# A change to a kernel

A Trainium2 kernel in raw Bass. Each change is traced through the code before it is run; then its result is given, and at the end why.

## The inputs

The reference program's inputs, by name, type and shape:

~~~text
L0_attn_hidden_states: float32 [2, 1024, 256]
L0_attn_Wq: float32 [2048, 256]
L0_attn_Wk: float32 [512, 256]
L0_attn_Wv: float32 [512, 256]
L0_attn_Wo: float32 [256, 2048]
L0_ffn_gate_w: float32 [64, 256]
L0_ffn_w_gate_up: float32 [64, 352, 256]
L0_ffn_w_down: float32 [64, 256, 176]
L0_ffn_ws_gate_up: float32 [704, 256]
L0_ffn_ws_down: float32 [256, 352]
~~~

## The kernel

This version passes the check below. Parts that the changes do not touch are left out, as marked.

~~~python
from contextlib import ExitStack
import numpy as np
import concourse.bass as bass
from concourse import mybir
F32 = mybir.dt.float32
F32R = mybir.dt.float32r
BF16 = mybir.dt.bfloat16
I32 = mybir.dt.int32
U32 = mybir.dt.uint32
ALU = mybir.AluOpType
ACT = mybir.ActivationFunctionType
AX = mybir.AxisListType
P = 128
B, S, H = 2, 1024, 256
T = B * S
HK = H // P
NH, NKV, HD = 16, 4, 128
GROUP = NH // NKV
HALF = S // 2
TILES = T // P
BT = S // P
WCOLS = (GROUP + 2) * HD
# ... lines 23 to 37 stand in the diff
MASKED = -1.0e30
KV_ROUND = 2
ROUNDS = B * NKV // KV_ROUND
# ... lines 41 to 83 left out
def attention(nc, dram, resid, consts):
    with ExitStack() as ctx:
        def sb(name, shape, dt=F32):
            return ctx.enter_context(nc.sbuf_tensor(name, shape, dt))
        def sem(name):
            return ctx.enter_context(nc.semaphore(name))
# ... lines 90 to 92 left out
        x_hi, x_lo = sb("x_hi", [P, HK, S], F32R), sb("x_lo", [P, HK, S], F32R)
# ... lines 94 to 101 left out
        turned = pair_of("turned", [P, HALF], F32)
# ... lines 103 to 106 left out
        empty = sb("empty", [P, ROW])
# ... lines 108 to 110 left out
        pt_ps = [ctx.enter_context(nc.psum_tensor(f"pt{i}", [P, 512], F32)) for i in range(2)]
        o_ps = ctx.enter_context(nc.psum_tensor("o_ps", [P, 512], F32))
        proj_ps = ctx.enter_context(nc.psum_tensor("proj_ps", [P, 512], F32))
        tables_in, resid_in = sem("tables_in"), sem("resid_in")
        x_in, w_in, wo_in, empty_out = sem("x_in"), sem("w_in"), sem("wo_in"), sem("empty_out")
        consts_made, const_step = sem("consts_made"), sem("const_step")
        x_hi_made, x_split = sem("x_hi_made"), sem("x_split")
# ... lines 118 to 142 left out
        def _(sp):
            sp.dma_start(cos[:], dram["cos"]).then_inc(tables_in, 16)
            sp.dma_start(sin[:], dram["sin"]).then_inc(tables_in, 16)
            def body(k, first, last):
# ... lines 147 to 150 left out
                for n in range(FIRST, FIRST + STEPS):
                    i = at(SPLIT_X, n)
                    if runs(i, SPLITS, first, last):
                        sp.wait_ge(x_split, now(k, SPLITS, i))
                        sp.dma_start(x_raw[:], dram["xT"][bass.ds(batch_of(k + i // SPLITS), 1), i % 2]
                                     .rearrange("o p k t -> (o p) k t")).then_inc(x_in, 16)
# ... lines 157 to 165 left out
                                     .rearrange("o p h c -> (o p) h c")).then_inc(wo_in, 16)
                    if first and n == FIRST + STEPS - 1:
                        sp.dma_start(resid[:], dram["x"].rearrange("(i p) c -> p i c", p=P)).then_inc(resid_in, 16)
# ... lines 169 to 175 stand in the diff
            sp.wait_ge(resid_in, 16)
        @block.gpsimd
        def _(pool):
            pool.sem_inc(x_split, SPLITS)
            pool.sem_inc(w_split, SPLITS)
            pool.sem_inc(wo_split, SPLITS)
            for s in (sin_made, turn_made, turn_split):
                pool.sem_inc(s, len(ROPES))
            pool.memset(ident[:], 0.0).then_inc(const_step, 1)
            pool.memset(causal[:], 0.0).then_inc(const_step, 1)
            pool.memset(empty[:], 0.0).then_inc(const_step, 1)
# ... lines 187 to 368 left out
        def _(pe):
# ... lines 370 to 381 left out
            def body(k, first, last):
# ... lines 383 to 428 left out
                for n in range(FIRST, FIRST + STEPS):
# ... lines 430 to 456 left out
                    if runs(j, PAIRS, first, last):
# ... lines 458 to 463 left out
                        for t in (range(count // 2) if n % 2 == 0 else range(count // 2, count)):
                            q0 = P if t == count - 1 else 0
                            qs = slice(q0, 2 * P)
                            mm = products(o_ps[:, qs], (v_hi[u][:, t, :], v_lo[u][:, t, :]),
                                          (pt_hi[j % 2][:, t, qs], pt_lo[j % 2][:, t, qs]), t == 0, t == count - 1)
                        if n % 2 == 1:
                            mm.then_inc(o_summed, 1)
                    use = fill_at(n)
# ... lines 472 to 477 stand in the diff
            return ctx.enter_context(nc.sbuf_tensor(name, shape, dt))
        def sem(name):
            return ctx.enter_context(nc.semaphore(name))
# ... lines 481 to 487 stand in the diff
        top_id = sb("top_id", [P, TILES, 8])
        shifted, exp_all = sb("shifted", [P, TILES, E]), sb("exp_all", [P, TILES, E])
        exp_top = sb("exp_top", [P, TILES, TOPK])
# ... lines 491 to 494 left out
        before, ones = sb("before", [P, P], BF16), sb("ones", [P, P], BF16)
        counts, counts_int = sb("counts", [P, E]), sb("counts_int", [P, E], I32)
        blocks, blocks_to, first_row = sb("blocks", [P, E]), sb("blocks_to", [P, E]), sb("first_row", [P, E])
        one_row = sb("one_row", [P, E])
        slot_of = sb("slot_of", [P, TILES, E])
# ... lines 500 to 513 stand in the diff
        moments_made, deviation_made, normed = sem("moments_made"), sem("deviation_made"), sem("normed")
        xt_turned, xt_made, logits_made = sem("xt_turned"), sem("xt_made"), sem("logits_made")
# ... lines 516 to 541 stand in the diff
            pool.memset(ones[:], 1.0).then_inc(const_step, 1)
            pool.memset(one_row[:], 1.0).then_inc(const_step, 1)
            pool.memset(goes_with[:], 1.0).then_inc(const_step, 1)
# ... lines 545 to 551 left out
            pool.iota(goes_with[:, :, :, 0], [[P, TILES], [T, WAYS]], base=0, channel_multiplier=1,
                      allow_small_or_imprecise_dtypes=True).then_inc(const_step, 1)
# ... lines 554 to 586 stand in the diff
            def then(ins):
                steps[0] += 1
                ins.then_inc(dve_step, 1)
                dve.wait_ge(dve_step, steps[0])
# ... lines 591 to 596 left out
            dve.tensor_scalar(deviation[:], moments[:, :, 1], EPS_LN, None, ALU.add).then_inc(moments_made, 1)
            dve.wait_ge(deviation_made, 1)
# ... lines 599 to 611 left out
            dve.tensor_tensor(exp_top[:], top[:, :, 0:TOPK], top[:, :, 0:1].broadcast_to([P, TILES, TOPK]),
                              ALU.subtract).then_inc(shifted_made, 1)
            dve.wait_ge(shifted_made, 1)
# ... lines 615 to 623 left out
            dve.sem_inc(mask_made, 1)
            dve.wait_ge(places_made, 1)
            then(dve.tensor_scalar(counts[:], counts_ps[:, 0:E], float(BLK - 1), None, ALU.add))
# ... lines 627 to 633 stand in the diff
            then(dve.tensor_tensor(slot_of[:], places_ps[:].rearrange("p (i e) -> p i e", e=E),
                                   first_row[:].unsqueeze(1).broadcast_to([P, TILES, E]), ALU.add))
# ... lines 636 to 638 left out
            dve.tensor_copy(slots_int[:], slots[:]).then_inc(slots_made, 1)
            dve.wait_ge(exps_made, 2)
            dve.tensor_reduce(sum_all[:], exp_all[:], AX.X, ALU.add)
            then(dve.tensor_reduce(sum_top[:], exp_top[:], AX.X, ALU.add))
            then(dve.scalar_tensor_tensor(out=sum_top[:], in0=sum_all[:], scalar=EPS_TOPK, in1=sum_top[:],
                                          op0=ALU.mult, op1=ALU.add))
# ... lines 645 to 665 stand in the diff
                    pe.wait_ge(xt_made, i - 1)
                for k in range(HK):
                    mm = nc.tensor.transpose(xt_ps[i % 2][:, k * P:(k + 1) * P], resid[:, i, k * P:(k + 1) * P], ident[:])
                mm.then_inc(xt_turned, 1)
            turn(0)
            for i in range(TILES):
                if i + 1 < TILES:
# ... lines 673 to 679 stand in the diff
            pe.wait_ge(consts_set, 1)
            picks = mask[:, (TOPK - 1) % 2]
            for i in range(TILES):
                mm = nc.tensor.matmul(counts_ps[:, 0:E], ones[:], picks[:, i, :], start=(i == 0), stop=(i == TILES - 1))
            mm.then_inc(places_made, 1)
            for i in range(TILES):
                out = places_ps[:, i * E:(i + 1) * E]
                mm = nc.tensor.matmul(out, before[:], picks[:, i, :], start=True, stop=(i == 0))
# ... lines 688 to 724 stand in the diff
        parts_in = [sem(f"parts_in{i}") for i in range(RING)]
        parts_used, dve_step = sem("parts_used"), sem("dve_step2")
        variance_made, deviation_made, normed, out_done = sem("variance_made"), sem("deviation_made"), sem("normed2"), sem("out_done")
        block = ctx.enter_context(nc.Block())
# ... lines 729 to 772 stand in the diff
                    pool.indirect_dma_start(
# ... lines 774 to 914 stand in the diff
    angle = np.concatenate([angle, angle], axis=-1).T
    sin = np.sin(angle) * HD ** -0.25
# ... lines 917 to 920 left out
        resid = ctx.enter_context(nc.sbuf_tensor("resid", [P, TILES, H], F32))
        consts = {"ident": ctx.enter_context(nc.sbuf_tensor("ident", [P, P], F32)),
                  "table": ctx.enter_context(nc.sbuf_tensor("table", [1, P + 1], I32))}
# ... lines 924 to 926 left out
def kernel(**inputs):
    import concourse.bacc as bacc
    from concourse.bass_utils import run_bass_kernel_spmd
    def given(name):
        return np.asarray(inputs[f"L0_{name}"])
    x = given("attn_hidden_states").reshape(T, H)
    cos, sin = rope_tables()
    qkv = np.concatenate([given("attn_Wq").reshape(NKV, GROUP * HD, H), given("attn_Wk").reshape(NKV, HD, H),
                          given("attn_Wv").reshape(NKV, HD, H)], axis=1)
    shared_up = given("ffn_ws_gate_up").reshape(2, SHARED, FFN, H).transpose(1, 0, 2, 3).reshape(SHARED, 2 * FFN, H)
# ... lines 937 to 944 stand in the diff
        "cos": cos, "sin": sin,
# ... lines 946 to 952 stand in the diff
    nc = bacc.Bacc("TRN2", target_bir_lowering=False, num_devices=1)
    dram = {k[3:]: nc.dram_tensor(k, v.shape, F32, kind="ExternalInput").ap() for k, v in arrays.items()}
# ... lines 955 to 961 stand in the diff
    return got.results[0]["out"]
~~~

## The check

Each version is built for the chip and then run in the instruction-level simulator with its race detector on. The run must end, and the outputs must be finite and agree with the reference within bounds. A version can fail by a data race, a semaphore race, a deadlock, NaN or inf, wrong values, a read of memory that it has not written, or a refusal by the build. The simulator fills memory that was never written with NaN and refuses most reads of bytes that still belong to an earlier tile.

## Change 1, to the kernel above

~~~diff
--- before.py
+++ after.py
@@ -23,15 +23,17 @@
 EPS_LN = 1e-5
 E, TOPK, FFN = 64, 6, 176
 SHARED = 2
-WAYS = TOPK + SHARED
+WAYS = TOPK
 TAIL = FFN - P
 UP_AT = 64
 GCOLS = 2 * P + UP_AT + TAIL
 BLK = 256
 SUB = BLK // P
-SHARED_BLOCKS = SHARED * T // BLK
-MAX_BLOCKS = SHARED_BLOCKS + T * TOPK // BLK + E - 1
-ROWS = (MAX_BLOCKS + 1) * BLK
+UNITS = SHARED * T // BLK
+MAX_BLOCKS = T * TOPK // BLK + E - 1
+LIST_BLOCKS = MAX_BLOCKS + 3
+ROWS = LIST_BLOCKS * BLK
+EMPTY_ROWS = 8
 ROW = H + 2
 SKIP = 1.0e6
 EPS_TOPK = 1e-20
@@ -169,7 +171,7 @@
                         sp.wait_ge(consts_made, 2)
                     if not first and n % 8 == 0:
                         sp.dma_start(dram["empty"][bass.ds(k * 8 + (n // 8 - 1), 1)].rearrange("o p r c -> (o p) r c"),
-                                     empty[:].unsqueeze(1).broadcast_to([P, 7, ROW])).then_inc(empty_out, 16)
+                                     empty[0:LIST_BLOCKS, :].unsqueeze(1).broadcast_to([LIST_BLOCKS, EMPTY_ROWS, ROW])).then_inc(empty_out, 16)
             run_rounds(sp, body)
             sp.wait_ge(empty_out, 16 * 8 * ROUNDS)
             sp.wait_ge(tables_in, 32)
@@ -472,6 +474,8 @@
                     if use and runs(use[1], per(use[0]), first, last):
                         fill(n, *use)
             run_rounds(pe, body)
+def done(n, back=0):
+    return n + 4 - back
 def routing(nc, dram, resid, consts):
     with ExitStack() as ctx:
         def sb(name, shape, dt=F32):
@@ -481,7 +485,7 @@
         ident = consts["ident"]
         stats, moments = sb("stats", [P, TILES, 6]), sb("moments", [P, TILES, 2])
         deviation, inv_dev = sb("deviation", [P, TILES]), sb("inv_dev", [P, TILES])
-        xt = sb("xt", [P, 2, HK, P])
+        xt = sb("xt", [P, HK, T])
         gate = sb("gate", [P, HK, E])
         logits = sb("logits", [P, TILES, E])
         top, top_at = sb("top", [P, TILES, 8]), sb("top_at", [P, TILES, 8], U32)
@@ -500,14 +504,20 @@
         product = sb("product", [P, TILES, E])
         slots, slots_int = sb("slots", [P, TILES, TOPK]), sb("slots_int", [P, TILES, TOPK], I32)
         goes_with = sb("goes_with", [P, TILES, WAYS, 2])
-        rows = sb("rows", [P, 2, WAYS, ROW])
+        rows = sb("rows", [P, TILES, WAYS, ROW])
         block_id = sb("block_id", [P, 1])
-        started, owner, owner_int = sb("started", [P, E]), sb("owner", [P, 2]), sb("owner_int", [P, 1], I32)
-        pairs, pairs_int = sb("pairs", [P, 1]), sb("pairs_int", [P, 1], I32)
+        started, owner, owner_int = sb("started", [P, E]), sb("owner", [P, 1]), sb("owner_int", [P, 1], I32)
+        triples, triples_int = sb("triples", [P, 1]), sb("triples_int", [P, 1], I32)
+        up_w, down_w = sb("shared_up", [P, SHARED, HK, GCOLS]), sb("shared_down", [P, SHARED, 2, H])
+        silu = [sb(f"shared_silu{i}", [P, 2, BLK]) for i in range(2)]
+        hidden = [sb(f"shared_hidden{i}", [P, 2, BLK]) for i in range(4)]
         logits_ps = ctx.enter_context(nc.psum_tensor("logits_ps", [P, TILES * E], F32))
         places_ps = ctx.enter_context(nc.psum_tensor("places_ps", [P, TILES * E], F32))
         xt_ps = [ctx.enter_context(nc.psum_tensor(f"xt_ps{i}", [P, 512], F32)) for i in range(2)]
         counts_ps = ctx.enter_context(nc.psum_tensor("counts_ps", [P, 512], F32))
+        gate_up_ps = [logits_ps[:, 512 * i:512 * (i + 1)] for i in range(2)]
+        tail_ps = xt_ps
+        y_ps = [places_ps[:, 512 * i:512 * (i + 1)] for i in range(2)]
         gate_in, table_out, table_in = sem("gate_in"), sem("table_out"), sem("table_in")
         consts_set, const_step, iotas = sem("consts_set"), sem("const_step"), sem("iotas")
         dve_step = sem("dve_step")
@@ -516,26 +526,23 @@
         shifted_made, exps_made = sem("shifted_made"), sem("exps_made")
         mask_made, places_made = sem("mask_made"), sem("places_made")
         slots_made, weights_made, table_made = sem("slots_made"), sem("weights_made"), sem("table_made")
-        rows_filled, rows_ready = sem("rows_filled"), sem("rows_ready")
-        sent = [sem(f"sent{i}") for i in range(2)]
-        shared_sent = [sem(f"shared_sent{i}") for i in range(2)]
+        rows_filled, rows_ready, sent = sem("rows_filled"), sem("rows_ready"), sem("sent")
+        shared_in = sem("shared_in")
+        gated, silu_made, hidden_made = sem("shared_gated"), sem("shared_silu_made"), sem("shared_hidden_made")
+        downed, added = sem("shared_downed"), sem("shared_added")
         block = ctx.enter_context(nc.Block())
-        shared_rows = dram["rows"][0:SHARED * T, :].rearrange("(s i p) c -> i s p c", s=SHARED, p=P)
         @block.sync
         def _(sp):
             sp.dma_start(gate[:], dram["gate"]).then_inc(gate_in, 16)
+            sp.dma_start(up_w[:], dram["shared_up"]).then_inc(shared_in, 16)
+            sp.dma_start(down_w[:, :, 0, :], dram["shared_down"]).then_inc(shared_in, 16)
+            sp.dma_start(down_w[0:TAIL, :, 1, :], dram["shared_down_tail"]).then_inc(shared_in, 16)
             sp.wait_ge(table_made, 1)
             sp.dma_start(dram["table"][0:P, :], owner_int[:]).then_inc(table_out, 16)
-            sp.dma_start(dram["table"][P:P + 1, :], pairs_int[0:1, :]).then_inc(table_out, 16)
+            sp.dma_start(dram["table"][P:P + 1, :], triples_int[0:1, :]).then_inc(table_out, 16)
             sp.wait_ge(table_out, 32)
             sp.dma_start(consts["table"][:], dram["table"].rearrange("r c -> c r")).then_inc(table_in, 16)
-            for i in range(TILES):
-                sp.wait_ge(rows_ready, i + 1)
-                for s in range(SHARED):
-                    sp.dma_start(shared_rows[i, s], rows[:, i % 2, TOPK + s, :]).then_inc(shared_sent[i % 2], 16)
             sp.wait_ge(table_in, 16)
-            for i in range(2):
-                sp.wait_ge(shared_sent[i], 16 * SHARED * TILES // 2)
         @block.gpsimd
         def _(pool):
             pool.memset(before[:], 1.0).then_inc(const_step, 1)
@@ -554,33 +561,37 @@
             pool.wait_ge(const_step, 8)
             pool.sem_inc(consts_set, 1)
             pool.wait_ge(slots_made, 1)
+            pool.wait_ge(rows_ready, 1)
             for i in range(TILES):
-                pool.wait_ge(rows_ready, i + 1)
                 for j in range(TOPK):
                     pool.indirect_dma_start(
                         out=dram["rows"], out_offset=bass.IndirectOffsetOnAxis(ap=slots_int[:, i, j:j + 1], axis=0),
-                        in_=rows[:, i % 2, j, :], in_offset=None, bounds_check=ROWS - 1,
-                        oob_is_err=False).then_inc(sent[i % 2], 16)
-            for i in range(2):
-                pool.wait_ge(sent[i], 16 * TOPK * TILES // 2)
+                        in_=rows[:, i, j, :], in_offset=None, bounds_check=ROWS - 1,
+                        oob_is_err=False).then_inc(sent, 16)
+            pool.wait_ge(sent, 16 * TOPK * TILES)
         @block.scalar
         def _(act):
             act.wait_ge(moments_made, 1)
             act.activation(deviation[:], deviation[:], ACT.Sqrt).then_inc(deviation_made, 1)
             for i in range(TILES):
                 act.wait_ge(xt_turned, i + 1)
-                if i >= 2:
-                    act.wait_ge(logits_made, i - 1)
-                act.activation(xt[:, i % 2].rearrange("p k t -> p (k t)"), xt_ps[i % 2][:, 0:H], ACT.Copy).then_inc(xt_made, 1)
-            act.wait_ge(shifted_made, 1)
-            act.activation(exp_all[:], shifted[:], ACT.Exp).then_inc(exps_made, 1)
-            act.activation(exp_top[:], exp_top[:], ACT.Exp).then_inc(exps_made, 1)
+                act.activation(xt[:, :, i * P:(i + 1) * P], xt_ps[i % 2][:, 0:H].rearrange("p (k t) -> p k t", k=HK),
+                               ACT.Copy).then_inc(xt_made, 1)
             for i in range(TILES):
-                if i >= 2:
-                    act.wait_ge(sent[i % 2], 16 * TOPK * (i // 2))
-                    act.wait_ge(shared_sent[i % 2], 16 * SHARED * (i // 2))
-                act.activation(rows[:, i % 2, :, 0:H], resid[:, i, :].unsqueeze(1).broadcast_to([P, WAYS, H]),
+                act.activation(rows[:, i, :, 0:H], resid[:, i, :].unsqueeze(1).broadcast_to([P, WAYS, H]),
                                ACT.Copy).then_inc(rows_filled, 1)
+                if i == TILES // 2:
+                    act.wait_ge(shifted_made, 1)
+                    act.activation(exp_all[:], shifted[:], ACT.Exp).then_inc(exps_made, 1)
+                    act.activation(exp_top[:], exp_top[:], ACT.Exp).then_inc(exps_made, 1)
+            act.sem_inc(silu_made, 3)
+            with act.Fori(0, UNITS // 4) as q:
+                for u in range(4):
+                    n = 4 * q + u
+                    act.wait_ge(gated, done(n))
+                    act.wait_ge(hidden_made, done(n, 2))
+                    nc.scalar.activation(silu[u % 2][:, 0, :], gate_up_ps[u % 2][:, 0:BLK], ACT.Silu)
+                    nc.scalar.activation(silu[u % 2][0:TAIL, 1, :], tail_ps[u % 2][0:TAIL, 0:BLK], ACT.Silu).then_inc(silu_made, 1)
         @block.vector
         def _(dve):
             steps = [0]
@@ -627,7 +638,7 @@
             then(dve.tensor_copy(counts_int[:], counts[:]))
             then(dve.tensor_scalar(counts_int[:], counts_int[:], BLK.bit_length() - 1, None, ALU.logical_shift_right))
             then(dve.tensor_copy(blocks[:], counts_int[:]))
-            then(dve.tensor_tensor_scan(blocks_to[:], one_row[:], blocks[:], float(SHARED_BLOCKS), ALU.mult, ALU.add))
+            then(dve.tensor_tensor_scan(blocks_to[:], one_row[:], blocks[:], 0.0, ALU.mult, ALU.add))
             then(dve.tensor_tensor(started[:], blocks_to[:], blocks[:], ALU.subtract))
             then(dve.tensor_scalar(first_row[:], started[:], float(BLK), None, ALU.mult))
             dve.wait_ge(places_made, 2)
@@ -645,21 +656,46 @@
             then(dve.reciprocal(sum_top[:], sum_top[:]))
             then(dve.tensor_tensor(goes_with[:, :, 0:TOPK, 1], exp_top[:],
                                    sum_top[:].unsqueeze(2).broadcast_to([P, TILES, TOPK]), ALU.mult))
-            for i in range(TILES):
-                dve.wait_ge(rows_filled, i + 1)
-                dve.tensor_copy(rows[:, i % 2, :, H:ROW], goes_with[:, i]).then_inc(rows_ready, 1)
-                if i == 0:
-                    then(dve.tensor_scalar(started[:], started[:], block_id[:], None, ALU.is_le))
-                    then(dve.tensor_reduce(owner[:, 0:1], started[:], AX.X, ALU.add))
-                    then(dve.tensor_scalar(owner[:, 1:2], block_id[:], float(SHARED_BLOCKS // SHARED), None, ALU.is_ge))
-                    then(dve.tensor_tensor(owner[:, 0:1], owner[:, 0:1], owner[:, 1:2], ALU.add))
-                    then(dve.tensor_copy(owner_int[:], owner[:, 0:1]))
-                    then(dve.tensor_copy(pairs_int[:], blocks_to[:, E - 1:E]))
-                    dve.tensor_scalar(pairs_int[:], pairs_int[:], 1, None,
-                                      ALU.logical_shift_right).then_inc(table_made, 1)
+            dve.wait_ge(rows_filled, TILES)
+            dve.tensor_copy(rows[:, :, :, H:ROW], goes_with[:]).then_inc(rows_ready, 1)
+            then(dve.tensor_scalar(started[:], started[:], block_id[:], None, ALU.is_le))
+            then(dve.tensor_reduce(owner[:], started[:], AX.X, ALU.add))
+            then(dve.tensor_scalar(owner[:], owner[:], 1.0, None, ALU.subtract))
+            then(dve.tensor_copy(owner_int[:], owner[:]))
+            then(dve.tensor_scalar(triples[:], blocks_to[:, E - 1:E], 171.0, 171.0, ALU.mult, ALU.add))
+            then(dve.tensor_copy(triples_int[:], triples[:]))
+            dve.tensor_scalar(triples_int[:], triples_int[:], 9, None,
+                              ALU.logical_shift_right).then_inc(table_made, 1)
+            dve.sem_inc(hidden_made, 3)
+            dve.sem_inc(added, 3)
+            def hide(first, u):
+                n, chunk = first + u, first // 2 + u // 2
+                dve.wait_ge(silu_made, done(n))
+                dve.wait_ge(downed, done(chunk, 2))
+                dve.tensor_tensor(hidden[u % 4][:, 0, :], silu[u % 2][:, 0, :], gate_up_ps[u % 2][:, BLK:2 * BLK], ALU.mult)
+                dve.tensor_tensor(hidden[u % 4][0:TAIL, 1, :], silu[u % 2][0:TAIL, 1, :],
+                                  tail_ps[u % 2][UP_AT:UP_AT + TAIL, 0:BLK], ALU.mult).then_inc(hidden_made, 1)
+            def add(first, u):
+                chunk = first // 2 + u // 2
+                dve.wait_ge(downed, done(chunk))
+                tok = resid[:].rearrange("p i c -> p (i c)")[:, bass.ds(chunk * (2 * H), 2 * H)]
+                dve.tensor_tensor(tok, y_ps[u // 2 % 2], tok, ALU.add).then_inc(added, 1)
+            hide(0, 0)
+            hide(0, 1)
+            with dve.Fori(0, UNITS // 4 - 1) as q:
+                for u in (2, 4):
+                    hide(4 * q, u)
+                    hide(4 * q, u + 1)
+                    add(4 * q, u - 2)
+            hide(UNITS - 4, 2)
+            hide(UNITS - 4, 3)
+            add(UNITS - 4, 0)
+            add(UNITS - 4, 2)
         @block.tensor
         def _(pe):
             pe.wait_ge(gate_in, 16)
+            pe.sem_inc(gated, 3)
+            pe.sem_inc(downed, 3)
             def turn(i):
                 pe.wait_ge(normed, i + 1)
                 if i >= 2:
@@ -673,7 +709,7 @@
                     turn(i + 1)
                 pe.wait_ge(xt_made, i + 1)
                 for k in range(HK):
-                    mm = nc.tensor.matmul(logits_ps[:, i * E:(i + 1) * E], xt[:, i % 2, k, :], gate[:, k, :],
+                    mm = nc.tensor.matmul(logits_ps[:, i * E:(i + 1) * E], xt[:, k, i * P:(i + 1) * P], gate[:, k, :],
                                           start=(k == 0), stop=(k == HK - 1))
                 mm.then_inc(logits_made, 1)
             pe.wait_ge(mask_made, 1)
@@ -688,37 +724,67 @@
                 for k in range(i):
                     mm = nc.tensor.matmul(out, ones[:], picks[:, k, :], start=False, stop=(k == i - 1))
             mm.then_inc(places_made, 1)
-def done(n, back=0):
-    return n + 3 - back
+            def gate_up(first, u):
+                n = first + u
+                pe.wait_ge(hidden_made, done(n, 2))
+                for out, c, z in ((gate_up_ps[u % 2][:, 0:BLK], 0, P), (gate_up_ps[u % 2][:, BLK:2 * BLK], P, 2 * P),
+                                  (tail_ps[u % 2][0:GCOLS - 2 * P, 0:BLK], 2 * P, GCOLS)):
+                    for k in range(HK):
+                        mm = nc.tensor.matmul(out, up_w[:, u % 2, k, c:z], xt[:, k, bass.ds((first // 2 + u // 2) * BLK, BLK)],
+                                              start=(k == 0), stop=(k == HK - 1))
+                mm.then_inc(gated, 1)
+            def down(first, u):
+                chunk = first // 2 + u // 2
+                pe.wait_ge(hidden_made, done(first + u + 1))
+                pe.wait_ge(added, done(chunk, 2))
+                for t in range(SUB):
+                    tok = slice(t * P, (t + 1) * P)
+                    out = y_ps[u // 2 % 2][:, t * H:(t + 1) * H]
+                    for v in range(SHARED):
+                        part = hidden[(u + v) % 4]
+                        nc.tensor.matmul(out, part[:, 0, tok], down_w[:, v, 0, :], start=(v == 0), stop=False)
+                        mm = nc.tensor.matmul(out, part[0:TAIL, 1, tok], down_w[0:TAIL, v, 1, :],
+                                              start=False, stop=(v == SHARED - 1))
+                mm.then_inc(downed, 1)
+            pe.wait_ge(shared_in, 48)
+            gate_up(0, 0)
+            gate_up(0, 1)
+            pe.wait_ge(slots_made, 1)
+            with pe.Fori(0, UNITS // 4 - 1) as q:
+                for u in (2, 4):
+                    gate_up(4 * q, u)
+                    gate_up(4 * q, u + 1)
+                    down(4 * q, u - 2)
+            gate_up(UNITS - 4, 2)
+            gate_up(UNITS - 4, 3)
+            down(UNITS - 4, 0)
+            down(UNITS - 4, 2)
 def experts(nc, dram, resid, consts, out):
     with ExitStack() as ctx:
         def sb(name, shape, dt=F32):
             return ctx.enter_context(nc.sbuf_tensor(name, shape, dt))
         def sem(name):
             return ctx.enter_context(nc.semaphore(name))
-        def both(name):
-            return [sem(f"{name}{i}") for i in range(2)]
+        def three(name, shape, dt=F32):
+            return [sb(f"{name}{i}", shape, dt) for i in range(3)]
         ident, table = consts["ident"], consts["table"]
-        up_w = [sb(f"up_w{i}", [P, HK, GCOLS]) for i in range(2)]
-        down_w = [sb(f"down_w{i}", [P, 2, H]) for i in range(2)]
-        x_in = [sb(f"x_in{i}", [P, SUB, ROW]) for i in range(2)]
-        xt = [sb(f"xt{i}", [P, HK, BLK]) for i in range(2)]
-        silu = [sb(f"silu{i}", [P, 2, BLK]) for i in range(2)]
-        hidden = [sb(f"hidden{i}", [P, 2, BLK]) for i in range(2)]
-        y_sb = [sb(f"y_sb{i}", [P, SUB, H]) for i in range(2)]
-        dest = [sb(f"dest{i}", [P, SUB], I32) for i in range(2)]
-        goes_with = sb("goes_with_all", [P, MAX_BLOCKS + 1, SUB, 2])
-        RING = 4
+        up_raw, up_hi, up_lo = three("up_raw", [P, HK, GCOLS]), three("up_hi", [P, HK, GCOLS], F32R), three("up_lo", [P, HK, GCOLS], F32R)
+        down_w, x_in = three("down_w", [P, 2, H]), three("x_in", [P, SUB, ROW])
+        x_hi, x_lo = three("xt_hi", [P, HK, BLK], F32R), three("xt_lo", [P, HK, BLK], F32R)
+        silu, hidden = three("silu", [P, 2, BLK]), three("hidden", [P, 2, BLK])
+        y_sb, dest, weight = three("y_sb", [P, SUB, H]), three("dest", [P, SUB], I32), three("weight", [P, SUB])
+        RING, GROUP_TILES = 4, 4
         parts = [sb(f"parts{i}", [P, WAYS, H]) for i in range(RING)]
         total = sb("total", [P, 2, H])
         stats, moments = sb("stats2", [P, TILES, 6]), sb("moments2", [P, TILES, 2])
         deviation, inv_dev = sb("deviation2", [P, TILES]), sb("inv_dev2", [P, TILES])
-        xt_ps = ctx.enter_context(nc.psum_tensor("x_ps", [P, 512], F32))
-        gate_up_ps = [ctx.enter_context(nc.psum_tensor(f"gate_up{i}", [P, 512], F32)) for i in range(2)]
-        tail_ps = [ctx.enter_context(nc.psum_tensor(f"tail{i}", [P, 512], F32)) for i in range(2)]
-        y_ps = [ctx.enter_context(nc.psum_tensor(f"y{i}", [P, 512], F32)) for i in range(2)]
-        up_in, down_in, rows_in, y_out = both("up_in"), both("down_in"), both("rows_in"), both("y_out")
-        x_turned, xt_made, goes_made = sem("x_turned"), sem("xt_made"), sem("goes_made")
+        x_ps = ctx.enter_context(nc.psum_tensor("x_ps", [P, 512], F32))
+        gate_up_ps = [ctx.enter_context(nc.psum_tensor(f"gate_up{i}", [P, 512], F32)) for i in range(3)]
+        tail_ps = [ctx.enter_context(nc.psum_tensor(f"tail{i}", [P, 512], F32)) for i in range(3)]
+        y_ps = ctx.enter_context(nc.psum_tensor("y_ps", [P, 512], F32))
+        up_in, down_in, rows_in, y_out = ([sem(f"{name}{i}") for i in range(3)] for name in ("up_in", "down_in", "rows_in", "y_out"))
+        x_turned, x_hi_made, x_split, noted = sem("x_turned"), sem("xt_hi_made"), sem("xt_split"), sem("noted")
+        up_hi_made, up_split = sem("up_hi_made"), [sem(f"up_split{k}") for k in range(HK)]
         gated, silu_made, hidden_made = sem("gated"), sem("silu_made"), sem("hidden_made")
         downed, y_made, y_sent = sem("downed"), sem("y_made"), sem("y_sent")
         send_begun, all_sent = sem("send_begun"), sem("all_sent")
@@ -729,44 +795,69 @@
         row_blocks = dram["rows"].rearrange("(n p s) c -> n p s c", p=P, s=SUB)
         results = dram["results"].rearrange("(j i p) c -> i p j c", j=WAYS, p=P)
         out_tiles = out.rearrange("b (i p) c -> (b i) p c", p=P)
-        def pairs_of(eng):
-            return eng.value_load(table[0:1, P:P + 1], min_val=SHARED_BLOCKS // 2, max_val=MAX_BLOCKS // 2)
+        def triples_of(eng):
+            return eng.value_load(table[0:1, P:P + 1], min_val=T * TOPK // BLK // 3, max_val=(MAX_BLOCKS + 1) // 3)
+        def block_of(i, u):
+            return 3 * i + u, u % 3, i + u // 3 + 1
+        def store(sp, g):
+            sp.wait_ge(normed, GROUP_TILES * (g + 1))
+            tiles = slice(g * GROUP_TILES, (g + 1) * GROUP_TILES)
+            sp.dma_start(out_tiles[tiles].rearrange("i p c -> p i c"), resid[:, tiles, :]).then_inc(out_done, 16)
         @block.sync
         def _(sp):
-            def load_rows(n, buf, count):
-                sp.wait_ge(x_turned, done(n, 2))
-                sp.wait_ge(goes_made, done(n, 2))
+            def expert_of(n):
+                return sp.value_load(table[0:1, bass.ds(n, 1)], min_val=0, max_val=E - 1)
+            def load_rows(i, u):
+                n, buf, _ = block_of(i, u)
+                sp.wait_ge(x_turned, done(n, 3))
+                sp.wait_ge(noted, done(n, 3))
                 sp.dma_start(x_in[buf][:], row_blocks[bass.ds(n, 1)].rearrange("o p s c -> (o p) s c")).then_inc(rows_in[buf], 16)
-            def load_weights(n, buf):
-                e = sp.value_load(table[0:1, bass.ds(n, 1)], min_val=0, max_val=E + SHARED - 1)
-                sp.wait_ge(gated, done(n, 2))
-                sp.dma_start(up_w[buf][:], dram["up"][bass.ds(e, 1)].rearrange("o p k c -> (o p) k c")).then_inc(up_in[buf], 16)
-                sp.wait_ge(downed, done(n, 2))
+            def load_up(i, u):
+                n, buf, _ = block_of(i, u)
+                e = expert_of(n)
+                for k in range(HK):
+                    sp.wait_ge(up_split[k], done(n, 3))
+                sp.dma_start(up_raw[buf][:], dram["up"][bass.ds(e, 1)].rearrange("o p k c -> (o p) k c")).then_inc(up_in[buf], 16)
+            def load_down(i, u):
+                n, buf, _ = block_of(i, u)
+                e = expert_of(n)
+                sp.wait_ge(downed, done(n, 3))
                 sp.dma_start(down_w[buf][:, 0, :], dram["down"][bass.ds(e, 1)].rearrange("o p c -> (o p) c")).then_inc(down_in[buf], 16)
                 sp.dma_start(down_w[buf][0:TAIL, 1, :], dram["down_tail"][bass.ds(e, 1)].rearrange("o p c -> (o p) c")).then_inc(down_in[buf], 16)
-            pairs = pairs_of(sp)
-            load_rows(0, 0, 0)
-            load_weights(0, 0)
-            load_rows(1, 1, 0)
-            with sp.Fori(0, pairs) as i:
-                for u in range(2):
-                    n = 2 * i + (1 + u)
-                    load_weights(n, (1 + u) % 2)
-                    load_rows(n + 1, u, 0)
+            triples = triples_of(sp)
+            load_up(0, 0)
+            load_rows(0, 0)
+            load_up(0, 1)
+            load_rows(0, 1)
+            load_down(0, 0)
+            load_up(0, 2)
+            with sp.Fori(0, triples) as i:
+                for u in range(1, 4):
+                    load_rows(i, u + 1)
+                    load_up(i, u + 2)
+                    load_down(i, u)
             sp.wait_ge(all_sent, 1)
             for t in range(TILES):
                 if t >= RING:
                     sp.wait_ge(parts_used, t - RING + 1)
                 sp.dma_start(parts[t % RING][:], results[t]).then_inc(parts_in[t % RING], 16)
-            for t in range(TILES):
-                sp.wait_ge(normed, t + 1)
-                sp.dma_start(out_tiles[t], resid[:, t, :]).then_inc(out_done, 16)
-            sp.wait_ge(out_done, 16 * TILES)
+                if t >= 2 * GROUP_TILES and t % GROUP_TILES == 0:
+                    store(sp, t // GROUP_TILES - 2)
+            store(sp, TILES // GROUP_TILES - 2)
+            store(sp, TILES // GROUP_TILES - 1)
+            sp.wait_ge(out_done, 16 * (TILES // GROUP_TILES))
         @block.gpsimd
         def _(pool):
+            pool.sem_inc(up_split[0], 3)
             pool.sem_inc(y_sent, 2)
             last_row = pool.to_reg(WAYS * T - 1)
-            def send(n, buf):
+            def split_up(i, u):
+                n, buf, _ = block_of(i, u)
+                pool.wait_ge(up_hi_made, done(n))
+                pool.tensor_tensor(up_lo[buf][:, 0, :], up_raw[buf][:, 0, :], up_hi[buf][:, 0, :].bitcast(F32),
+                                   ALU.subtract).then_inc(up_split[0], 1)
+            def send(i, u):
+                n, buf, _ = block_of(i, u)
                 pool.wait_ge(y_made, done(n))
                 pool.sem_inc(send_begun, 1)
                 for s in range(SUB):
@@ -774,141 +865,194 @@
                         out=dram["results"], out_offset=bass.IndirectOffsetOnAxis(ap=dest[buf][:, s:s + 1], axis=0),
                         in_=y_sb[buf][:, s, :], in_offset=None, bounds_check=last_row,
                         oob_is_err=False).then_inc(y_out[buf], 16)
-            def sent(buf, count):
+            def landed(i, u):
+                _, buf, count = block_of(i, u)
                 pool.wait_ge(y_out[buf], 16 * SUB * count)
                 pool.sem_inc(y_sent, 1)
-            pairs = pairs_of(pool)
+            triples = triples_of(pool)
+            for u in range(3):
+                split_up(0, u)
+            split_up(1, 0)
             send(0, 0)
-            with pool.Fori(0, pairs) as i:
-                sent(0, i + 1)
-                send(2 * i + 1, 1)
-                sent(1, i + 1)
-                send(2 * i + 2, 0)
-            sent(0, pairs + 1)
+            with pool.Fori(1, triples) as i:
+                for u in range(-1, 2):
+                    split_up(i, u + 2)
+                    send(i, u - 1)
+                    landed(i, u - 2)
+            for u in range(-1, 1):
+                split_up(triples, u + 2)
+                send(triples, u - 1)
+                landed(triples, u - 2)
+            send(triples, 0)
+            landed(triples, -1)
+            landed(triples, 0)
             pool.sem_inc(all_sent, 1)
         @block.scalar
         def _(act):
-            act.sem_inc(xt_made, 2)
-            act.sem_inc(silu_made, 2)
-            def turned(n, buf):
+            act.sem_inc(x_hi_made, 3)
+            act.sem_inc(up_hi_made, 3)
+            act.sem_inc(silu_made, 3)
+            def x_upper(i, u):
+                n, buf, _ = block_of(i, u)
                 act.wait_ge(x_turned, done(n))
-                act.wait_ge(gated, done(n, 2))
-                nc.scalar.activation(xt[buf][:].rearrange("p k t -> p (k t)"), xt_ps[:], ACT.Copy).then_inc(xt_made, 1)
-            def gate(n, buf):
+                act.wait_ge(gated, done(n, 3))
+                nc.scalar.activation(x_hi[buf][:].rearrange("p k t -> p (k t)"), x_ps[:], ACT.Copy).then_inc(x_hi_made, 1)
+            def up_upper(i, u):
+                n, buf, count = block_of(i, u)
+                act.wait_ge(up_in[buf], 16 * count)
+                act.wait_ge(gated, done(n, 3))
+                nc.scalar.activation(up_hi[buf][:], up_raw[buf][:], ACT.Copy).then_inc(up_hi_made, 1)
+            def gate(i, u):
+                n, buf, _ = block_of(i, u)
                 act.wait_ge(gated, done(n))
-                act.wait_ge(hidden_made, done(n, 2))
+                act.wait_ge(hidden_made, done(n, 3))
                 nc.scalar.activation(silu[buf][:, 0, :], gate_up_ps[buf][:, 0:BLK], ACT.Silu)
                 nc.scalar.activation(silu[buf][0:TAIL, 1, :], tail_ps[buf][0:TAIL, 0:BLK], ACT.Silu).then_inc(silu_made, 1)
-            pairs = pairs_of(act)
-            turned(0, 0)
+            triples = triples_of(act)
+            up_upper(0, 0)
+            x_upper(0, 0)
+            up_upper(0, 1)
+            x_upper(0, 1)
             gate(0, 0)
-            turned(1, 1)
-            with act.Fori(0, pairs) as i:
-                for u in range(2):
-                    n = 2 * i + (1 + u)
-                    gate(n, (1 + u) % 2)
-                    turned(n + 1, u)
-            act.wait_ge(variance_made, 1)
-            nc.scalar.activation(deviation[:], deviation[:], ACT.Sqrt).then_inc(deviation_made, 1)
+            up_upper(0, 2)
+            with act.Fori(0, triples) as i:
+                for u in range(1, 4):
+                    x_upper(i, u + 1)
+                    gate(i, u)
+                    up_upper(i, u + 2)
+            for g in range(TILES // GROUP_TILES):
+                act.wait_ge(variance_made, g + 1)
+                tiles = slice(g * GROUP_TILES, (g + 1) * GROUP_TILES)
+                nc.scalar.activation(deviation[:, tiles], deviation[:, tiles], ACT.Sqrt).then_inc(deviation_made, 1)
         @block.vector
         def _(dve):
-            dve.sem_inc(goes_made, 2)
-            dve.sem_inc(hidden_made, 2)
-            dve.sem_inc(y_made, 2)
-            def note(n, buf, count):
+            dve.sem_inc(x_split, 3)
+            dve.sem_inc(noted, 3)
+            dve.sem_inc(up_split[1], 3)
+            dve.sem_inc(hidden_made, 3)
+            dve.sem_inc(y_made, 3)
+            def x_lower(i, u):
+                n, buf, _ = block_of(i, u)
+                dve.wait_ge(x_hi_made, done(n))
+                dve.tensor_tensor(x_lo[buf][:].rearrange("p k t -> p (k t)"), x_ps[:],
+                                  x_hi[buf][:].rearrange("p k t -> p (k t)").bitcast(F32), ALU.subtract).then_inc(x_split, 1)
+            def note(i, u):
+                n, buf, count = block_of(i, u)
                 dve.wait_ge(rows_in[buf], 16 * count)
-                dve.tensor_copy(goes_with[:, bass.ds(n, 1)].rearrange("p o s c -> p (o s) c"), x_in[buf][:, :, H:ROW]).then_inc(goes_made, 1)
-            def hide(n, buf):
+                dve.wait_ge(y_sent, done(n, 3))
+                dve.tensor_copy(dest[buf][:], x_in[buf][:, :, H])
+                dve.tensor_copy(weight[buf][:], x_in[buf][:, :, H + 1]).then_inc(noted, 1)
+            def split_up(i, u):
+                n, buf, _ = block_of(i, u)
+                dve.wait_ge(up_hi_made, done(n))
+                dve.tensor_tensor(up_lo[buf][:, 1, :], up_raw[buf][:, 1, :], up_hi[buf][:, 1, :].bitcast(F32),
+                                  ALU.subtract).then_inc(up_split[1], 1)
+            def hide(i, u):
+                n, buf, _ = block_of(i, u)
                 dve.wait_ge(silu_made, done(n))
-                dve.wait_ge(downed, done(n, 2))
+                dve.wait_ge(downed, done(n, 3))
                 dve.tensor_tensor(hidden[buf][:, 0, :], silu[buf][:, 0, :], gate_up_ps[buf][:, BLK:2 * BLK], ALU.mult)
                 dve.tensor_tensor(hidden[buf][0:TAIL, 1, :], silu[buf][0:TAIL, 1, :], tail_ps[buf][UP_AT:UP_AT + TAIL, 0:BLK],
                                   ALU.mult).then_inc(hidden_made, 1)
-            def weigh(n, buf):
+            def weigh(i, u):
+                n, buf, _ = block_of(i, u)
                 dve.wait_ge(downed, done(n))
-                dve.wait_ge(y_sent, done(n, 2))
-                dve.wait_ge(goes_made, done(n))
-                dve.tensor_copy(dest[buf][:], goes_with[:, bass.ds(n, 1), :, 0].rearrange("p o s -> p (o s)"))
-                for s in range(SUB):
-                    ins = dve.tensor_tensor(y_sb[buf][:, s, :], y_ps[buf][:, s * H:(s + 1) * H],
-                                            goes_with[:, bass.ds(n, 1), s, 1].broadcast_to([P, H]), ALU.mult)
-                ins.then_inc(y_made, 1)
-            pairs = pairs_of(dve)
-            note(0, 0, 1)
+                dve.wait_ge(noted, done(n))
+                dve.tensor_tensor(y_sb[buf][:], y_ps[:].rearrange("p (s c) -> p s c", s=SUB),
+                                  weight[buf][:].unsqueeze(2).broadcast_to([P, SUB, H]), ALU.mult).then_inc(y_made, 1)
+            triples = triples_of(dve)
+            split_up(0, 0)
+            x_lower(0, 0)
+            note(0, 0)
+            split_up(0, 1)
+            x_lower(0, 1)
+            note(0, 1)
             hide(0, 0)
-            note(1, 1, 1)
-            with dve.Fori(0, pairs) as i:
-                hide(2 * i + 1, 1)
-                note(2 * i + 2, 0, i + 2)
-                weigh(2 * i, 0)
-                hide(2 * i + 2, 0)
-                note(2 * i + 3, 1, i + 2)
-                weigh(2 * i + 1, 1)
-            weigh(2 * pairs, 0)
+            split_up(0, 2)
+            with dve.Fori(0, triples) as i:
+                for u in range(1, 4):
+                    x_lower(i, u + 1)
+                    hide(i, u)
+                    weigh(i, u - 1)
+                    note(i, u + 1)
+                    split_up(i, u + 2)
+            weigh(triples, 0)
             steps = [0]
             def then(ins):
                 steps[0] += 1
                 ins.then_inc(dve_step, 1)
                 dve.wait_ge(dve_step, steps[0])
+            def norm(g):
+                tiles = slice(g * GROUP_TILES, (g + 1) * GROUP_TILES)
+                dve.wait_ge(deviation_made, g + 1)
+                then(dve.reciprocal(inv_dev[:, tiles], deviation[:, tiles]))
+                for t in range(g * GROUP_TILES, (g + 1) * GROUP_TILES):
+                    dve.tensor_scalar(resid[:, t, :], resid[:, t, :], moments[:, t, 0:1], inv_dev[:, t:t + 1],
+                                      ALU.subtract, ALU.mult).then_inc(normed, 1)
             for t in range(TILES):
                 dve.wait_ge(parts_in[t % RING], 16 * (t // RING + 1))
-                ins = dve.tensor_reduce(total[:, t % 2, :], parts[t % RING][:].rearrange("p j c -> p c j"), AX.X, ALU.add)
-                ins.then_inc(parts_used, 1)
+                dve.tensor_reduce(total[:, t % 2, :], parts[t % RING][:].rearrange("p j c -> p c j"), AX.X,
+                                  ALU.add).then_inc(parts_used, 1)
                 dve.wait_ge(parts_used, t + 1)
                 then(dve.tensor_tensor(resid[:, t, :], resid[:, t, :], total[:, t % 2, :], ALU.add))
                 then(dve.bn_stats(stats[:, t, :], resid[:, t, :]))
                 then(dve.bn_aggr(moments[:, t, :], stats[:, t, :]))
-            dve.tensor_scalar(deviation[:], moments[:, :, 1], EPS_LN, None, ALU.add).then_inc(variance_made, 1)
-            dve.wait_ge(deviation_made, 1)
-            then(dve.reciprocal(inv_dev[:], deviation[:]))
-            for t in range(TILES):
-                dve.tensor_scalar(resid[:, t, :], resid[:, t, :], moments[:, t, 0:1], inv_dev[:, t:t + 1],
-                                  ALU.subtract, ALU.mult).then_inc(normed, 1)
+                g = t // GROUP_TILES
+                if t % GROUP_TILES == GROUP_TILES - 1:
+                    tiles = slice(g * GROUP_TILES, (g + 1) * GROUP_TILES)
+                    dve.tensor_scalar(deviation[:, tiles], moments[:, tiles, 1], EPS_LN, None, ALU.add).then_inc(variance_made, 1)
+                if t % GROUP_TILES == 0 and g > 0:
+                    norm(g - 1)
+            norm(TILES // GROUP_TILES - 1)
         @block.tensor
         def _(pe):
-            pe.sem_inc(x_turned, 2)
-            pe.sem_inc(gated, 2)
-            pe.sem_inc(downed, 2)
-            def turn(n, buf, count):
+            pe.sem_inc(x_turned, 3)
+            pe.sem_inc(gated, 3)
+            pe.sem_inc(downed, 3)
+            def turn(i, u):
+                n, buf, count = block_of(i, u)
                 pe.wait_ge(rows_in[buf], 16 * count)
-                pe.wait_ge(xt_made, done(n, 1))
+                pe.wait_ge(x_split, done(n, 1))
                 for k in range(HK):
                     for s in range(SUB):
-                        mm = nc.tensor.transpose(xt_ps[:, k * BLK + s * P:k * BLK + (s + 1) * P],
+                        mm = nc.tensor.transpose(x_ps[:, k * BLK + s * P:k * BLK + (s + 1) * P],
                                                  x_in[buf][:, s, k * P:(k + 1) * P], ident[:])
                 mm.then_inc(x_turned, 1)
-            def gate_up(n, buf, count):
-                pe.wait_ge(up_in[buf], 16 * count)
-                pe.wait_ge(xt_made, done(n))
-                pe.wait_ge(hidden_made, done(n, 2))
+            def gate_up(i, u):
+                n, buf, _ = block_of(i, u)
+                pe.wait_ge(x_split, done(n))
+                for k in range(HK):
+                    pe.wait_ge(up_split[k], done(n))
+                pe.wait_ge(hidden_made, done(n, 3))
                 for out, c, z in ((gate_up_ps[buf][:, 0:BLK], 0, P), (gate_up_ps[buf][:, BLK:2 * BLK], P, 2 * P),
                                   (tail_ps[buf][0:GCOLS - 2 * P, 0:BLK], 2 * P, GCOLS)):
                     for k in range(HK):
-                        mm = nc.tensor.matmul(out, up_w[buf][:, k, c:z], xt[buf][:, k, :], start=(k == 0), stop=(k == HK - 1))
+                        nc.tensor.matmul(out, up_hi[buf][:, k, c:z], x_hi[buf][:, k, :], start=(k == 0), stop=False)
+                        nc.tensor.matmul(out, up_hi[buf][:, k, c:z], x_lo[buf][:, k, :], start=False, stop=False)
+                        mm = nc.tensor.matmul(out, up_lo[buf][:, k, c:z], x_hi[buf][:, k, :], start=False, stop=(k == HK - 1))
                 mm.then_inc(gated, 1)
-            def down(n, buf, count):
+            def down(i, u):
+                n, buf, count = block_of(i, u)
                 pe.wait_ge(down_in[buf], 32 * count)
                 pe.wait_ge(hidden_made, done(n))
-                pe.wait_ge(y_made, done(n, 2))
+                pe.wait_ge(y_made, done(n, 1))
                 for s in range(SUB):
                     tok = slice(s * P, (s + 1) * P)
-                    nc.tensor.matmul(y_ps[buf][:, s * H:(s + 1) * H], hidden[buf][:, 0, tok], down_w[buf][:, 0, :],
+                    nc.tensor.matmul(y_ps[:, s * H:(s + 1) * H], hidden[buf][:, 0, tok], down_w[buf][:, 0, :],
                                      start=True, stop=False)
-                    mm = nc.tensor.matmul(y_ps[buf][:, s * H:(s + 1) * H], hidden[buf][0:TAIL, 1, tok], down_w[buf][0:TAIL, 1, :],
+                    mm = nc.tensor.matmul(y_ps[:, s * H:(s + 1) * H], hidden[buf][0:TAIL, 1, tok], down_w[buf][0:TAIL, 1, :],
                                           start=False, stop=True)
                 mm.then_inc(downed, 1)
-            pairs = pairs_of(pe)
-            turn(0, 0, 1)
-            gate_up(0, 0, 1)
-            turn(1, 1, 1)
-            with pe.Fori(0, pairs) as i:
-                gate_up(2 * i + 1, 1, i + 1)
-                turn(2 * i + 2, 0, i + 2)
-                down(2 * i, 0, i + 1)
-                gate_up(2 * i + 2, 0, i + 2)
-                turn(2 * i + 3, 1, i + 2)
-                down(2 * i + 1, 1, i + 1)
-            down(2 * pairs, 0, pairs + 1)
+            triples = triples_of(pe)
+            turn(0, 0)
+            gate_up(0, 0)
+            turn(0, 1)
+            with pe.Fori(0, triples) as i:
+                for u in range(1, 4):
+                    gate_up(i, u)
+                    turn(i, u + 1)
+                    down(i, u - 1)
+            down(triples, 0)
 def rope_tables():
     inv = (1.0 / 10000.0 ** (np.arange(0, HD, 2, dtype=np.float64) / HD)).astype(np.float32)
     angle = (np.arange(S, dtype=np.float32)[:, None] * inv[None, :]).astype(np.float64)
@@ -937,8 +1081,9 @@
     up = np.concatenate([shared_up, given("ffn_w_gate_up")], axis=0)
     gap = np.zeros((E + SHARED, UP_AT - TAIL, H), up.dtype)
     up = np.concatenate([up[:, 0:P], up[:, FFN:FFN + P], up[:, P:FFN], gap, up[:, FFN + P:]], axis=1)
-    shared_down = given("ffn_ws_down").reshape(H, SHARED, FFN).transpose(1, 0, 2)
-    down = np.concatenate([shared_down, given("ffn_w_down")], axis=0).transpose(0, 2, 1)
+    up = up.reshape(E + SHARED, GCOLS, HK, P).transpose(0, 3, 2, 1)
+    shared_down = given("ffn_ws_down").reshape(H, SHARED, FFN).transpose(2, 1, 0)
+    down = given("ffn_w_down").transpose(0, 2, 1)
     arrays = {
         "x": x,
         "xT": x.reshape(B, 2, HALF, HK, P).transpose(0, 1, 4, 3, 2),
@@ -946,7 +1091,8 @@
         "w": qkv.reshape(NKV, WCOLS, HK, P).transpose(0, 3, 2, 1),
         "wo": given("attn_Wo").reshape(H, NKV, GROUP, HD).transpose(1, 3, 2, 0),
         "gate": given("ffn_gate_w").reshape(E, HK, P).transpose(2, 1, 0),
-        "up": up.reshape(E + SHARED, GCOLS, HK, P).transpose(0, 3, 2, 1),
+        "shared_up": up[0:SHARED].transpose(1, 0, 2, 3), "up": up[SHARED:],
+        "shared_down": shared_down[0:P], "shared_down_tail": shared_down[P:],
         "down": down[:, 0:P], "down_tail": down[:, P:],
     }
     arrays = {f"in_{k}": np.ascontiguousarray(v) for k, v in arrays.items()}
@@ -955,7 +1101,7 @@
     dram["rows"] = nc.dram_tensor("rows_dram", (ROWS, ROW), F32, kind="Internal").ap()
     dram["results"] = nc.dram_tensor("results_dram", (WAYS * T, H), F32, kind="Internal").ap()
     dram["table"] = nc.dram_tensor("table_dram", (P + 1, 1), I32, kind="Internal").ap()
-    dram["empty"] = dram["rows"][SHARED * T:, :].rearrange("(n p r) c -> n p r c", p=P, r=7)
+    dram["empty"] = dram["rows"].rearrange("(n p r) c -> n p r c", p=LIST_BLOCKS, r=EMPTY_ROWS)
     out = nc.dram_tensor("out", (B, S, H), F32, kind="ExternalOutput").ap()
     build(nc, dram, out)
     got = run_bass_kernel_spmd(nc, [arrays], core_ids=[0])
~~~

### Trace

1. Hunks in order.
- Constants: `WAYS` becomes 6. `MAX_BLOCKS` = 48+63 = 111, `LIST_BLOCKS` = 114, `ROWS` = 29184, and `EMPTY_ROWS` = 8.
- SP fill of `dram["empty"]`: new shape `[114, 8, ROW]`, semaphore `empty_out`.
- `done(n, back)` moves up and becomes `n + 4 - back`.
- Routing buffers: `xt` and `rows` become whole-size. Shared-expert weights, `silu` and `hidden` are added. `gate_up_ps`, `tail_ps` and `y_ps` alias `logits_ps`, `xt_ps` and `places_ps`. New semaphores are `shared_in`, `gated`, `silu_made`, `hidden_made`, `downed`, `added`.
- Routing engines: scatters come from `rows[:, i]` with one `sent`. ACT, DVE and PE gain a shared-expert pipeline; `triples` replaces `pairs`.
- Experts: three buffers per stage, a hi/lo split of `up` and `x`, single `x_ps` and `y_ps`, reordered loops on all five engines, `noted`, grouped output norm.
- Host: arrays are split into shared and routed; `dram["empty"]` is re-cut.

2. Empty fill: does it cover the list? 114*8 = 912 rows per piece, and 29184/912 = 32 pieces. The index `k * 8 + (n // 8 - 1)` gives 8 pieces per round, and `ROUNDS` is 4, so 32. The wait `16 * 8 * ROUNDS` agrees. The source `empty[0:LIST_BLOCKS, :]` is memset by Pool. Closed.

3. Triples count: `(b+1)*171 >> 9`. For b=48: 49*171 = 8379, giving 16, which equals the `min_val` 2048*6/256/3. For b=111: 19152>>9 = 37, which equals the `max_val`. Blocks run 0..3*triples, covering b. The highest row block loaded is `load_rows(i, 4)` at i=36: 3*36+4 = 112, below 114. The highest table entry is 113, below 128. Both are in bounds.

4. Routing PSUM aliases. Two banks each for `logits_ps`, `places_ps` and `xt_ps`, plus one for `counts_ps`, make 7. Could `y_ps` overwrite `places_ps` too early? PE executes `pe.wait_ge(slots_made, 1)` before the first `down`; `slots_made` follows the `slot_of` read of `places_ps`. Could `tail_ps` overwrite `xt_ps`? PE has already waited `xt_made` up to 16, after ACT's last read. `logits_ps` is read by DVE in omitted lines, before `mask_made` if the copy stands there; those lines are left out.

5. Routing semaphores. Every one of `gated`, `silu_made`, `hidden_made`, `downed`, `added` starts with `sem_inc(…, 3)`, so finishing item n brings it to n+4 = `done(n)`, and `done(n, 2)` = n+2 means item n-2 is finished. First trip: `gate_up(0,0)` waits `hidden_made` >= 2 and `gate_up(0,1)` >= 3, both met by the seed. `gate_up(2)` waits for 4, that is, hidden 0. `hide` for unit 4 waits `downed` >= 4 for chunk 0, which owns `hidden[0..1]`; good. PE order is gate_up 2, 3, down 0, gate_up 4, 5, down 1. DVE order is hide 2, 3, add 0, hide 4, 5, add 1. Last trip q=2 reaches unit 13; the tail adds 14, 15 and chunks 6, 7. No cycle.

6. Resid: DVE's `add` rewrites `resid` while ACT copies it to `rows`? DVE has waited `rows_filled` for `TILES` first. Closed.

7. Space in the experts phase: PSUM is 1+3+3+1 = 8 banks, exactly the eight which the Trainium skill's PSUM page gives. The `up` buffers are 9*2944 = 26496 bytes per partition and the rest is small. In routing, `rows` takes 16*6*258*4 = 99072 bytes, the largest item, with `xt` and `resid` 16384 each. Neither exceeds the usable 208 KiB by the printed buffers.

8. Experts seeds under the new `done`. Seeded with 3: `x_turned`, `gated`, `downed`, `x_hi_made`, `up_hi_made`, `silu_made`, `x_split`, `noted`, both `up_split`, `hidden_made`, `y_made`. `y_sent` is seeded by `pool.sem_inc(y_sent, 2)`, a line that the diff keeps. Does that count still suit its reader? The only reader is `note`: `dve.wait_ge(y_sent, done(n, 3))`, that is, n+1. Its other increments are in `landed`, one per block. So note n needs 2 + landed >= n+1, meaning n-1 blocks landed: blocks 0..n-2. A three-buffer ring would need only blocks up to n-3. Note 0 needs 1 and note 1 needs 2, both met by the seed. Note 2 needs 3, thus block 0 landed.

9. Stricter alone is not fatal, so the Pool order decides. Pool runs `split_up` 0, 1, 2, 3, then `send(0, 0)`, then `pool.Fori(1, triples)`. At i=1, u=-1: `split_up(1, 1)` is block 4; `send(1, -2)` has n = 3-2 = 1; `landed(1, -3)` has n = 0, buf 0, count 1-1+1 = 1. So block 0's `landed` increment stands behind `send` of block 1. That send executes `pool.wait_ge(y_made, done(n))` = 5, met only after two `weigh` calls (3+2).

10. DVE order in its first trip, i=0, u=1: `x_lower(0,2)`, `hide(0,1)`, `weigh(0,0)`, `note(0,2)`, `split_up(0,3)`. Then u=2: `x_lower(0,3)`, `hide(0,2)`, `weigh(0,1)`. So `weigh` of block 1 comes after `note` of block 2 on the same in-order engine. `y_made` stands at 4 when DVE stops at `note(0,2)`.

11. Cycle: DVE at `note(0,2)` waits for `y_sent` 3 with 2 present. The third comes from `landed` of block 0. Pool reaches that only past `send` of block 1, which needs `y_made` 5. That needs `weigh(0,1)`, behind the blocked `note`. Might a different increment help? `send` raises only `send_begun`; the DMA raises `y_out`, which only `landed` reads. Pool also cannot pass `split_up` of later blocks for help, as nothing there raises `y_sent`. The loop runs at least 16 triples, so every run meets this.

12. Remaining places: PE `down` waits `y_made` `done(n, 1)`, matching single `y_ps`; `turn` waits `x_split` `done(n, 1)`, matching single `x_ps`. `up_raw` reload waits both halves of `up_split`. These close.

13. Ranking: the forecast is a hang in the experts' first trip, certain on every schedule. The cause is a `y_sent` seed one too low for the new `done`, together with `landed` trailing `send` by one block. No earlier fault emerged from the printed routing lines.

Verdict before the run: it deadlocks (chance of passing: 3 in 100).

### Result

The version deadlocked.

~~~text
DeadlockException: Deadlock detected!
simulate(): machine quiescent with 7 timeline(s) still parked — deadlock:
  Core 0: DVE waits for PL, PL waits for DVE.
  The program has branches, so an instruction said to be still to come may never run.
  Core 0: DVE is stuck at I-10591 (TensorCopy, kernel.py:943): y_sent (Sem189) is 2 and must be >= 3. PL I-10353 (EventSemaphore, just before kernel.py:857) would add 1, but comes 4 instructions after I-10347, where PL is stuck; 6 more instructions would add to it.
  Core 0: PL is stuck at I-10347 (EventSemaphore, just before kernel.py:864): y_made (Sem188) is 4 and must be >= 5. DVE I-10582 (TensorTensor, kernel.py:961) adds 1 on each pass of its loop, and DVE is stuck in that loop at I-10591; 3 more instructions would add to it.
  Core 0: ACT is stuck at I-10502 (EventSemaphore, just before kernel.py:899): x_turned (Sem177) is 7 and must be >= 8. PE I-10910 (Matmult, kernel.py:1018) adds 1 on each pass of its loop, and PE is stuck in that loop at I-10969; 2 more instructions would add to it.
  Core 0: PE is stuck at I-10969 (EventSemaphore, just before kernel.py:1030): xt_split (Sem179) is 6 and must be >= 7. DVE I-10569 (TensorTensor, kernel.py:937) adds 1 on each pass of its loop, and DVE is stuck in that loop at I-10591; 2 more instructions would add to it.
  Core 0: SP is stuck at I-11104 (FusedRegOps, just before kernel.py:814): noted (Sem180) is 5 and must be >= 6. DVE I-10592 (TensorCopy, kernel.py:944) would add 1, but comes 1 instruction after I-10591, where DVE is stuck; 2 more instructions would add to it.
~~~

## Trying a fix

Steps 8 to 11 found this: DVE's y_sent stands at the seed of 2 and needs 3 at `note` of block 2, while PL's y_made stands at 4 and needs 5 from `weigh` of block 1. ACT, PE and SP queue behind. The seed must be 3.

~~~diff
--- before.py
+++ after.py
@@ -850,5 +850,5 @@
         def _(pool):
             pool.sem_inc(up_split[0], 3)
-            pool.sem_inc(y_sent, 2)
+            pool.sem_inc(y_sent, 3)
             last_row = pool.to_reg(WAYS * T - 1)
             def split_up(i, u):
~~~

With the seed at 3, `note` of block n needs landings only through n-3, the last owner of its buffer. Block 3 needs block 0's landing, behind `weigh` of block 1, which precedes that note, and behind Pool's split of block 4, whose inputs do not need that note. The last note, 3*triples+1, follows the same pattern. `dest` and `y_sb` stay guarded. The remaining risk is a fault later in the expert or output phase. Chance of passing: 91 in 100.

The patched version passed the check.

The run bears out the cause: with the seed at 3 the deadlock is gone, and no later fault shows in the simulator; the patched version was not run on a chip. The patch cures the fault. It gives up no part of the change and restores the slack that three buffers allow. `done(n, 4)` in `note`, with the seed left at 2, would set the same bound.

## Why change 1 failed

The deciding rule comes from the code: each engine runs its stream in order, so a wait must not stand ahead of the work that its own increment needs. Before the change the same bound, n+1 on a seed of 2, was harmless: it stood in `weigh`, as two buffers require, and Pool ran `sent` for a block before it sent the next one. A chip running these instructions would hang too, since every remaining increment of either semaphore stands behind the two blocked waits; not run.

The trace in hindsight. Step 8 decided it by recounting the `y_sent` seed against its reader, and steps 9 to 11 closed the cycle. Step 8's claim that the only reader is `note` holds. Step 4 left the `logits_ps` read to omitted lines; the patched version's run reports no conflict there in the simulator. Step 7 formed no full SBUF total, and its "the rest is small" passes over `parts`, which takes 4*6*256*4 = 24576 bytes per partition, nearly as much as the `up` buffers; the build accepted the sum. The routing pipeline of step 5 and the single `x_ps` and `y_ps` of step 12 likewise showed no fault in that run, for the simulator only.

To carry over. When a ring grows from two buffers to three and the shared offset in `done` changes, recount the starting value of every semaphore read through it, including seeds on lines that the diff does not touch, and then check whether the stricter wait stands ahead of the work that would meet it.
